# A change to a kernel

A Trainium2 kernel in raw Bass. Each change is traced through the code before it is run; then its result is given, and at the end why.

## The inputs

From the reference program:

~~~python
kernel_name = 'mk_seq_preln_d1_jaxref_r8_daf3a8'
~~~

The reference program's inputs, by name, type and shape:

~~~text
L0_attn_x: float32 [1, 2048, 256]
L0_attn_global_tokens: float32 [1, 16, 256]
L0_attn_ln_scale: float32 [256]
L0_attn_ln_bias: float32 [256]
L0_attn_Wq: float32 [256, 256]
L0_attn_Wk: float32 [256, 256]
L0_attn_Wv: float32 [256, 256]
L0_attn_Wo: float32 [256, 256]
L0_ffn_gate_w: float32 [64, 256]
L0_ffn_w_gate: float32 [64, 176, 256]
L0_ffn_w_up: float32 [64, 176, 256]
L0_ffn_w_down: float32 [64, 256, 176]
L0_ffn_sh_gate: float32 [352, 256]
L0_ffn_sh_up: float32 [352, 256]
L0_ffn_sh_down: float32 [256, 352]
~~~

## The kernel

This version passes the check below. Parts that the changes do not touch are left out, as marked.

~~~python
from contextlib import ExitStack
from itertools import groupby
import concourse.bass as bass
from concourse import mybir
F32 = mybir.dt.float32
BF16 = mybir.dt.bfloat16
I32 = mybir.dt.int32
U32 = mybir.dt.uint32
ALU = mybir.AluOpType
ACT = mybir.ActivationFunctionType
AX = mybir.AxisListType
P = 128
T, D = 2048, 256
NT = T // P
DC = D // P
H, HD, G, WIN = 16, 16, 16, 32
BLK = 64
NB = P // BLK
WK = WIN + BLK
NK = WK + G
RG = 4
NJ = H // RG
HV = HD + 1
EX, TOPK, F, FS = 64, 6, 176, 352
CAP = 2 * ((T * TOPK + EX - 1) // EX)
MAIN = 256
TPE = CAP // P
FT = F - P
W1C = 2 * P + 64 + FT
META = D
ROW = 272
ZW = 2176
ZN = EX * P * ROW // (P * ZW)
LN_EPS = 1e-5
SM_SCALE = float(HD) ** -0.5
# ... lines 36 to 41 stand in the diff
NPAIR = (NT - NL - NTL) // 2
NTP = NTL // 2
NQ = NT // 4
WARM = (10, 3, 2)
PIECES = ((0, 1), (1, 3), (4, 4), (8, 4), (12, 4))
NORMED = (0, 1, NQ, 2 * NQ)
BY_DVE = range(2, 6)
FSP = FC * P
AHEAD = 12
FIXED = UN
LEVELS = ((1, 128), (2, 124), (2, 120), (1, 116), (1, 112), (8, 108), (8, 104), (7, 100), (8, 96), (7, 92),
          (2, 88), (7, 84), (3, 80), (2, 76), (1, 72))
BY_RANK = [P] * FIXED + [h for n, h in LEVELS for _ in range(n)]
RUNS = ((0, 20), (44, EX), (20, 44))
RANKS = [r for first, end in RUNS for r in range(first, end)]
HALF = [BY_RANK[r] for r in RANKS]
KEY = 1 << 18
WSLOT = 2 * W1C + 2 * D
class Step:
    def __init__(self, off, i=None, coef=0):
        self.off, self.i, self.coef = off, i, coef
    def __add__(self, n):
        return Step(self.off + n, self.i, self.coef)
    def __sub__(self, n):
        return self + -n
    def times(self, per, n=0):
        const = per * self.off + n
        return const if self.i is None else self.i * (per * self.coef) + const
    def turn(self, per, n=0, ring=UN):
        const = per * (self.off // ring) + n
        return const if self.i is None else self.i * (per * self.coef // ring) + const
    @property
    def slot(self):
        return self.off % UN
    @property
    def odd(self):
        return self.off % 2
    def first(self, n=1):
        return self.i is None and self.off < n
def build(nc, x, glob, ln_s, ln_b, wq, wk, wv, wo, gate, w1, w2, shg, shu, shd, out):
    rows = nc.dram_tensor("expert_rows", (EX * CAP, ROW), F32, kind="Internal").ap()
    acc_b = nc.dram_tensor("acc_b", (T, D), F32, kind="Internal").ap()
    with ExitStack() as ctx:
        def sb(name, shape, dt=F32):
            return ctx.enter_context(nc.sbuf_tensor(name, shape, dt))
        def sem(name):
            return ctx.enter_context(nc.semaphore(name))
        def sem2(name, n=2):
            return [sem(f"{name}{j}") for j in range(n)]
        PS = ctx.enter_context(nc.psum_tensor("PS", [P, 8, 512], F32))
        passed = sem("passed")
        def hold(e, sm, value):
            e.wait_ge(sm, value)
            if not isinstance(value, int):
                e.sem_inc(passed, 1)
# ... lines 97 to 105 left out
        wq_s, wk_s, wv_s, wo_s = (sb(n, [P, DC, D]) for n in ("wq_s", "wk_s", "wv_s", "wo_s"))
# ... lines 107 to 109 left out
        shd_s = sb("shd_s", [P, 3, D])
        XN = sb("XN", [P, 2, D])
# ... lines 112 to 131 left out
        SMX = sb("SMX", [P, NT * D])
        SM = SMX[:, 0:2 * H * NK].rearrange("p (t h k) -> p t h k", t=2, h=H)
        XA = SMX[:, 0:NTL * D].rearrange("p (t d) -> p t d", t=NTL)
# ... lines 135 to 137 left out
        AO = sb("AO", [P, 2, D])
        AOT = sb("AOT", [P, 2, DC, P])
        X1 = sb("X1", [P, NT, D])
        XR = sb("XR", [P, UN, ROW])
# ... lines 142 to 145 left out
        etop = sb("etop", [P, TOPK])
# ... lines 147 to 151 left out
        hot = sb("hot", [P, 2, TOPK, EX], BF16)
        half = sb("half", [P, TOPK // 2, EX], BF16)
        hotp = sb("hotp", [P, TOPK, EX])
        M = sb("M", [P, 2, EX], BF16)
        Macc = sb("Macc", [P, EX], BF16)
        place = sb("place", [P, TOPK])
        over = sb("over", [P, TOPK])
        slotf = sb("slotf", [P, TOPK])
        slot = sb("slot", [P, UN, TOPK], I32)
        expert_col = sb("expert_col", [EX, P])
        tie = sb("tie", [EX, EX])
        room = sb("room", [1, EX])
        rank_at = sb("rank_at", [EX, EX])
        count_e = sb("count_e", [EX, 1])
        diag = sb("diag", [EX, EX])
        key_row = sb("key_row", [EX, EX])
        key_col = sb("key_col", [EX, 1])
        above = sb("above", [EX, EX])
        rank = sb("rank", [EX, 1])
        at_rank = sb("at_rank", [EX, EX])
        by_rank = sb("by_rank", [P, EX])
        ids = sb("ids", [1, EX], I32)
        excess = sb("excess", [1, EX])
        most = sb("most", [1, 1])
        spill = sb("spill", [1, 1])
        crowded = sb("crowded", [1, 1], I32)
        TH = sb("TH", [P, FC, P])
        SG1 = sb("SG1", [P, FC, P])
        SH = sb("SH", [P, FC, P])
        TH2 = sb("TH2", [P, FC, 2 * P])
        SG2 = sb("SG2", [P, FC, 2 * P])
        SH2 = sb("SH2", [P, FC, 2 * P])
        W1 = sb("W1", [P, UN, DC, W1C])
        W2 = sb("W2", [P, UN, 2, D])
# ... lines 186 to 197 stand in the diff
        VW_flat = VW[:, :, :, :, :].rearrange("p u n h v -> p (u n h v)")
        lent = [(XB_flat, k) for k in range(3)] + [(zero[:, :], 0)] + [(SMX[:, :], k) for k in range(3)] + [(VW_flat, 0)]
        def w1_home(j):
            if j < UN:
                return W1[:, j]
            flat, k = lent[j - UN]
            return flat[:, k * WSLOT:k * WSLOT + 2 * W1C].rearrange("p (c n) -> p c n", c=DC)
        def w2_home(j):
            if j < UN:
                return W2[:, j]
            flat, k = lent[j - UN]
            return flat[:, k * WSLOT + 2 * W1C:(k + 1) * WSLOT].rearrange("p (t d) -> p t d", t=2)
        W1S = [w1_home(j) for j in range(AHEAD)]
        W2S = [w2_home(j) for j in range(AHEAD)]
        gkv_loaded, wq_loaded = sem("gkv_loaded"), sem("wq_loaded")
        ln_loaded, wog_loaded = sem("ln_loaded"), sem("wog_loaded")
        ident_ready, mask_ready = sem("ident_ready"), sem("mask_ready")
        sh_loaded = sem("sh_loaded")
        init_done = sem("init_done")
        dconst = sem("dconst")
        zero_ready, tile_zeroed = sem("zero_ready"), sem2("tile_zeroed", TPE)
        glob_done, glob_evac, glob_values = sem("glob_done"), sem("glob_evac"), sem("glob_values")
        x_loaded = sem2("x_loaded", len(PIECES))
        dve_l = sem("dve_l")
# ... lines 222 to 228 left out
        vw_loaded = sem2("vw_loaded", UN)
# ... lines 230 to 232 left out
        ao_ready, x2_ready = sem("ao_ready"), sem("x2_ready")
        var_ready, rstd_ready = sem("var_ready"), sem("rstd_ready")
        x2t_done, x2t_evac = sem("x2t_done"), sem("x2t_evac")
        gate_done, pos_done = sem("gate_done"), sem("pos_done")
        gmax_ready, gexp_ready, topi_ready = sem("gmax_ready"), sem("gexp_ready"), sem("topi_ready")
        choice_ready, wts_ready = sem("choice_ready"), sem("wts_ready")
        m_ready, macc_ready = sem("m_ready"), sem("macc_ready")
        pos_read = sem("pos_read")
        token_ready = sem("token_ready")
        slot_ready, slot_stored = sem("slot_ready"), sem2("slot_stored", UN)
        cnt_done, order_const = sem("cnt_done"), sem("order_const")
        rank_ready, order_done, order_ready = sem("rank_ready"), sem("order_done"), sem("order_ready")
        routed = sem("routed")
        g_done, u_done = sem("g_done"), sem("u_done")
        tanh_ready, sg_ready = sem("tanh_ready"), sem("sg_ready")
        g2_done, u2_done, d2_done = sem("g2_done"), sem("u2_done"), sem("d2_done")
        th2_ready, sg2_ready, sh2_ready = sem("th2_ready"), sem("sg2_ready"), sem("sh2_ready")
        sh_mul, shd_done, sh_add = sem("sh_mul"), sem("shd_done"), sem("sh_add")
        b_ready, out_filled = sem("b_ready"), sem("out_filled")
        ew_loaded = sem2("ew_loaded", AHEAD)
        w2_doubled = sem("w2_doubled")
        idx_ready = sem("idx_ready")
        xg_loaded = sem2("xg_loaded", UN)
        dve_e = sem("dve_e")
        et_done, et_evac = sem("et_done"), sem("et_evac")
# ... lines 258 to 264 stand in the diff
        S_ps = PS[:, 0:4, 0:NJ * NK].rearrange("p g (j k) -> p g j k", j=NJ)
        SM_v = SM[:, :, :, :].rearrange("p t (g j) k -> p t g j k", g=RG)
        PT_ps = PS[0:NK, 0:4, :].rearrange("p g (j q) -> p g j q", j=NJ)
        AOT_ps = PS[:, 4, 0:D].rearrange("p (c q) -> p c q", c=DC)
        XT_ps = PS[:, 4, D:2 * D].rearrange("p (c q) -> p c q", c=DC)
        O_ps = PS[:, 4, 0:H * HV].rearrange("p (h v) -> p h v", h=H)
        X2T_ps = PS[:, 5, 0:D].rearrange("p (c q) -> p c q", c=DC)
        gate_ps = PS[:, 5, D:D + EX]
        pos_ps = PS[:, 5, D + EX:D + 2 * EX]
        cnt_ps = PS[:, 5, D + 2 * EX:D + 3 * EX]
        order_ps = PS[:, 5, 0:EX]
        sorted_ps = PS[0:1, 5, EX:2 * EX]
        down_ps = PS[:, 6, 0:D]
        V_ps = PS[:, 6, 0:D]
        WO_ps = PS[:, 6, D:2 * D]
        last_pos_ps = PS[:, 6, 0:EX]
        u_ps = PS[:, 6, 0:FSP].rearrange("p (f t) -> p f t", f=FC)
        Q_ps = PS[:, 7, 0:D].rearrange("p (c q) -> p c q", c=DC)
        K_ps = PS[:, 7, D:2 * D].rearrange("p (c q) -> p c q", c=DC)
        g_ps = PS[:, 7, 0:FSP].rearrange("p (f t) -> p f t", f=FC)
        LB, LP, LC, LD, LE, LF = 1, 2, 3, 4, 5, 6
        def steps(step):
            for j in range(max(LP + NT + NPAIR + 1, NT + LF)):
                step(j)
# ... lines 289 to 297 left out
        def pair_ps(first, h):
            n = (2 - h) * 2 * P
            return PS[:, first + h, 0:n].rearrange("p (f t) -> p f t", t=2 * P)
# ... lines 301 to 304 left out
        def in_flight(engine, step, even):
            if not even:
                for p in range(EX):
                    step(Step(p))
                return
            for p in range(AHEAD):
                step(Step(p))
            with engine.Fori(0, EX // AHEAD - 2) as i:
                for j in range(AHEAD):
                    step(Step(AHEAD + j, i, AHEAD))
            for p in range(AHEAD * (EX // AHEAD - 1), EX):
                step(Step(p))
        def rest_in_flight(engine, step):
            with engine.Fori(0, EX // AHEAD) as i:
                for j in range(AHEAD):
                    step(Step(EX + j, i, AHEAD))
            for p in range(EX + EX // AHEAD * AHEAD, 2 * EX):
                step(Step(p))
        def has(e, end):
            return e.i is not None or 0 <= e.off < end
        def even_half(e):
            return P
        def graded_half(e):
            return HALF[e.off]
        def moved(half):
# ... lines 330 to 337 stand in the diff
            return v[b * P:(b + n) * P, :].rearrange("(t p) d -> p t d", p=P)
        TAIL = (4, 7)
        NE = 3
        ctx.enter_context(nc.allow_low_precision(reason="whole numbers up to 16"))
        block = ctx.enter_context(nc.Block())
        def zero_piece(engine, t, k):
            dst = rows.rearrange("(e t p) r -> t e (p r)", t=TPE, p=P)[t].rearrange("e (h w) -> e h w", h=2)
            return engine.dma_start(dst[:, :, k * ZW:(k + 1) * ZW], zero[:, :])
        @block.sync
        def _(sp):
            def piece(q):
                t, n = PIECES[q]
                sp.dma_start(X1[:, t:t + n, :], x[t * P:(t + n) * P, :].rearrange("(t p) d -> p t d", p=P))\
                  .then_inc(x_loaded[q], 16)
            piece(0)
            sp.dma_start(lns[:, 0, :], ln_s).then_inc(ln_loaded, 16)
            sp.dma_start(lns[:, 1, :], ln_b).then_inc(ln_loaded, 16)
            for q in range(1, len(PIECES)):
                piece(q)
            chunk = "(c p) n -> p c n"
            for dst, src in ((wo_s, wo), (gate_s, gate)):
                sp.dma_start(dst[:, :, :], src.rearrange(chunk, p=P)).then_inc(wog_loaded, 16)
            sp.dma_start(shg_s[:, :, 0:FS], shg.rearrange(chunk, p=P)).then_inc(sh_loaded, 16)
            sp.dma_start(shu_s[:, :, 0:FS], shu.rearrange(chunk, p=P)).then_inc(sh_loaded, 16)
            sp.dma_start(shd_s[:, 0:2, :], shd[0:2 * P, :].rearrange(chunk, p=P)).then_inc(sh_loaded, 16)
            sp.dma_start(shd_s[0:FS - 2 * P, 2, :], shd[2 * P:FS, :]).then_inc(sh_loaded, 16)
            def weights(e, j):
                sp.dma_start(W1S[j], w1[bass.ds(e, 1)].rearrange("e p c n -> p (e c) n")).then_inc(ew_loaded[j], 16)
                sp.dma_start(W2S[j][:, 0, :], w2[bass.ds(e, 1), 0:P].rearrange("e p n -> p (e n)")).then_inc(ew_loaded[j], 16)
                sp.dma_start(W2S[j][0:FT, 1, :], w2[bass.ds(e, 1), P:F].rearrange("e p n -> p (e n)"))\
                  .then_inc(ew_loaded[j], 16)
            slots = rows.rearrange("(e s) r -> e s r", e=EX)
            def expert_rows(e, j, first, nt, half=P):
                h = moved(half)
                sp.dma_start(XG[0:h, j, 0:nt, :],
                             slots[bass.ds(e, 1), first:first + nt * h, :].rearrange("e (p t) r -> p (e t) r", t=nt))\
                  .then_inc(xg_loaded[j], 16)
            def expert(p):
                return sp.value_load(ids[0:1, bass.ds(p, 1)], min_val=0, max_val=EX - 1)
# ... lines 377 to 401 left out
            for j in range(FIXED, AHEAD - 2):
                weights(expert(j), j)
            full = sp.value_load(crowded[0:1, 0:1], min_val=0, max_val=T)
            with sp.If(full < 1):
                for p in range(EX - UN):
# ... lines 407 to 410 left out
                    if p < 2:
                        weights(expert(AHEAD - 2 + p), AHEAD - 2 + p)
                    if p + AHEAD < EX:
                        sp.wait_ge(dn_done, p + 1)
                        weights(expert(p + AHEAD), p % AHEAD)
            with sp.Else():
                for j in range(AHEAD - 2, AHEAD):
                    weights(expert(j), j)
                with sp.Fori(0, EX // AHEAD - 1) as i:
                    for j in range(AHEAD):
                        hold(sp, et_done, i * AHEAD + (j + 1))
                        hold(sp, idx_ready, i * AHEAD + (j + 1))
                        expert_rows(expert(i * AHEAD + (j + UN)), j % UN, 0, 2)
                        hold(sp, dn_done, i * AHEAD + (j + 1))
                        weights(expert(i * AHEAD + (j + AHEAD)), j)
                for p in range(EX - EX % AHEAD - AHEAD, EX - UN):
# ... lines 427 to 429 left out
                    if p + AHEAD < EX:
                        sp.wait_ge(dn_done, p + 1)
                        weights(expert(p + AHEAD), p % AHEAD)
                def rest(p, j):
                    hold(sp, idx_ready, p + (EX - UN + 1))
                    hold(sp, dn_done, p + (EX - UN + 1))
                    e = expert(p)
                    expert_rows(e, j % UN, MAIN, 1)
                    weights(e, j % AHEAD)
                with sp.Fori(0, EX // AHEAD) as i:
                    for j in range(AHEAD):
                        rest(i * AHEAD + j, EX + j)
                for p in range(EX - EX % AHEAD, EX):
# ... lines 443 to 453 left out
        def _(pe):
            def warm(n):
                for _ in range(n):
                    pe.matmul(PS[0:WK, 5, 0:P], ident[:, 0:WK], ident[:, :], start=True, stop=True)
            pe.wait_ge(ident_ready, 1)
            warm(WARM[0])
            def global_keys():
                pe.wait_ge(gkv_loaded, 16 * 3)
                for c in range(DC):
                    for d in range(DC):
                        mm = pe.matmul(PS[:, 0, c * G:(c + 1) * G], wk_s[:, d, c * P:(c + 1) * P], gT[:, d, :],
                                       start=(d == 0), stop=(d == DC - 1))
                mm.then_inc(glob_done, 1)
            def global_values():
                for d in range(DC):
                    mm = pe.matmul(PS[WK:NK, 5, 0:D], gT[:, d, :], wv_s[:, d, :], start=(d == 0), stop=(d == DC - 1),
# ... lines 470 to 485 left out
            def step(s):
# ... lines 487 to 514 left out
                if live(a):
# ... lines 516 to 530 left out
                    elif a < LP:
# ... lines 532 to 657 left out
            def pair_down(p):
# ... lines 659 to 664 left out
                for t in range(2):
                    for f in range(FC):
                        mm = pe.matmul(PS[:, ps, t * D:(t + 1) * D], hid[:, f, t * P:(t + 1) * P], shd_s[:, f, :],
# ... lines 668 to 769 left out
            full = pe.value_load(crowded[0:1, 0:1], min_val=0, max_val=T)
            def experts(nt, end, half):
                def rows_t(e):
                    h = half(e)
                    pe.wait_ge(xg_loaded[e.slot], e.turn(16, 16))
                    if not e.first(2):
                        pe.wait_ge(et_evac, e.times(1, -1))
                    for t in range(nt):
                        for d in range(DC):
                            mm = pe.transpose(PS[:, e.odd, d * MAIN + t * h:d * MAIN + (t + 1) * h],
                                              XG[0:h, e.slot, t, d * P:(d + 1) * P], ident[0:h, 0:h])
                    mm.then_inc(et_done, 1)
                def hidden(e):
                    j, q, n = home(e), e.odd, nt * half(e)
                    pe.wait_ge(ew_loaded[j], e.turn(48, 48, AHEAD))
# ... lines 785 to 787 left out
                    for u in range(2):
                        for d in range(DC):
                            mm = pe.matmul(PS[:, 2 + q, u * MAIN:u * MAIN + n], W1S[j][:, d, u * P:(u + 1) * P],
                                           XET[:, q, d, 0:n], start=(d == 0), stop=(d == DC - 1))
                    mm.then_inc(gu_done, 1)
                    for d in range(DC):
                        mm = pe.matmul(PS[0:W1C - 2 * P, TAIL[q], 0:n], W1S[j][:, d, 2 * P:W1C], XET[:, q, d, 0:n],
                                       start=(d == 0), stop=(d == DC - 1))
                    mm.then_inc(gt_done, 1)
                def down(e):
                    j, q, h = home(e), e.odd, half(e)
# ... lines 799 to 801 left out
                    if not e.first():
                        pe.wait_ge(y_ready, sums_before(e, nt))
                    c = slice(q * D, (q + 1) * D)
                    for t in range(nt):
                        pe.matmul(PS[0:h, 5 + t, c], HE[:, q, 0, t * h:(t + 1) * h], W2S[j][:, 0, :], start=True, stop=False)
                    for t in range(nt):
                        r = slice(64 * t, 64 * t + FT)
                        mm = pe.matmul(PS[0:h, 5 + t, c], HE[r, q, 1, t * h:(t + 1) * h], W2S[j][r, 1, :],
                                       start=False, stop=True)
                    mm.then_inc(dn_done, 1)
                def step(e):
                    if has(e + 1, end):
                        hidden(e + 1)
                    if has(e + 2, end):
# ... lines 816 to 847 left out
        def _(act):
# ... lines 849 to 863 left out
            def globals_in():
                act.wait_ge(glob_done, 1)
                gk = PS[:, 0, 0:DC * G].rearrange("p (c g) -> p c g", c=DC)
# ... lines 867 to 882 left out
            def queries_keys(a):
# ... lines 884 to 886 left out
                for e in range(2):
                    act.mul(QT[:, a % 2, :, :, e, :], Q_ps.rearrange("p c (k q) -> p c k q", k=NB), parity[:, e:e + 1])
# ... lines 889 to 895 left out
            def step(s):
                a, b1, b2, c, d1, d2, e1 = (s - k for k in (0, LB, LP, LC, LD, LE, LE))
                if s == LF + 1:
                    na = T // P * D // 4
# ... lines 900 to 952 left out
                if live(d1):
# ... lines 954 to 959 left out
                    act.activation(etop[:, :], top[:, 0:TOPK], ACT.Exp, bias=gmax[:, 0:1], accum_out=esum[:, 0:1])
# ... lines 961 to 975 left out
            def router_exps(d1):
# ... lines 977 to 979 left out
                act.activation(etop[:, :], top[:, 0:TOPK], ACT.Exp, bias=gmax[:, 0:1], accum_out=esum[:, 0:1])
# ... lines 981 to 990 left out
            pt_copies(B, 0)
            pt_copies(B, 2)
            router_exps(B - 2)
            pair_tanh(0)
            rows_out(B - 1)
            attended_out(B)
            router_exps(B - 1)
            pair_tanh(1)
            rows_out(B)
            router_exps(B)
            for p in range(2, NPAIR):
                pair_tanh(p)
            act.wait_ge(order_ready, 1)
            full = act.value_load(crowded[0:1, 0:1], min_val=0, max_val=T)
            def experts(nt, end, half):
                def silus(e):
                    q, n = e.odd, nt * half(e)
                    act.wait_ge(gu_done, e.times(1, 1))
                    if not e.first(2):
                        act.wait_ge(h_ready, e.times(2, -2))
                    act.activation(SL[:, q, 0, 0:n], PS[:, 2 + q, 0:n], ACT.Silu).then_inc(silu_ready, 1)
                    act.wait_ge(gt_done, e.times(1, 1))
                    act.activation(SL[0:FT, q, 1, 0:n], PS[0:FT, TAIL[q], 0:n], ACT.Silu).then_inc(silu_ready, 1)
                def weighted(e):
# ... lines 1015 to 1025 stand in the diff
                    act.copy(W2S[j][64:64 + FT, 1, :], W2S[j][0:FT, 1, :]).then_inc(w2_doubled, 1)
                def step(e):
                    if has(e + 1, end):
                        silus(e + 1)
                    weighted(e)
                    if nt == 2 and has(e + 2, end):
                        doubled(e + 2)
                if nt == 1:
                    silus(Step(EX))
                    rest_in_flight(act, step)
                    return
                doubled(Step(0))
                doubled(Step(1))
                silus(Step(0))
                in_flight(act, step, half is even_half)
            def closing():
                for p in range(NPAIR, NPAIR + NTP):
                    for h, fs in pair_halves():
                        act.wait_ge(g2_done, 2 * p + h + 1)
                        if p > NPAIR:
                            act.wait_ge(sh2_ready, 2 * (p - 1) + h + 1)
                        elif p > 0:
                            act.wait_ge(sg2_ready, 2 * (p - 1) + h + 1)
                        act.activation(TH2[:, fs, :], pair_ps(0, h), ACT.Silu).then_inc(th2_ready, 1)
            with act.If(full < 1):
# ... lines 1051 to 1058 left out
        def _(dve):
# ... lines 1060 to 1064 left out
            dve.tensor_reduce(parity[:, :], ident[:, :].rearrange("p (b e d) -> p e b d", e=2, d=HD), AX.XY, ALU.add)\
               .then_inc(dconst, 2)
            class Chain:
                def __init__(self, sem, s, per, base=0):
                    self.sem, self.s, self.per, self.n, self.base = sem, s, per, 0, base
                def __call__(self, ins, held=False):
# ... lines 1071 to 1073 left out
                    if held:
                        hold(dve, self.sem, value)
                    else:
                        dve.wait_ge(self.sem, value)
                def end(self):
# ... lines 1079 to 1090 left out
            def global_values():
                dve.wait_ge(glob_done, 2)
                for t in range(UN):
                    for k in range(NB):
                        i = dve.tensor_copy(VW[WK:NK, t, k, :, 0:HD], PS[WK:NK, 5, 0:D].rearrange("p (h v) -> p h v", h=H))
                i.then_inc(glob_values, 1)
            def clear():
                dve.memset(Macc[:, :], 0.0)
                dve.memset(ones[:, :], 1.0)
                dve.memset(XR[:, :, META:ROW], 0.0)
# ... lines 1101 to 1106 left out
            def link(ins):
                linked[0] += 1
                ins.then_inc(dve_l, 1)
                dve.wait_ge(dve_l, linked[0])
# ... lines 1111 to 1113 left out
            def residual(c):
# ... lines 1115 to 1118 left out
                signal(dve.scalar_tensor_tensor(out=x1, in0=x1, scalar=res_scale[:, c:c + 1], in1=WO_ps,
                                                op0=ALU.mult, op1=ALU.add), x1_ready, c + 1)
# ... lines 1121 to 1124 left out
                dve.tensor_scalar(veps[:, :], mv3[:, 1:2], LN_EPS, None, ALU.add).then_inc(var_ready, 1)
            def weights(d2):
                wts = XR[:, d2 % UN, META + TOPK:META + 2 * TOPK]
                dve.wait_ge(gexp_ready, d2 + 1)
                link(dve.scalar_tensor_tensor(out=wsum[:, :], in0=gsum[:, :], scalar=1e-20, in1=esum[:, :],
                                              op0=ALU.mult, op1=ALU.add))
                link(dve.reciprocal(winv[:, :], wsum[:, :]))
                dve.tensor_scalar(wts, etop[:, :], winv[:, 0:1], None, ALU.mult).then_inc(wts_ready, 1)
            def marks(d2, ps=pos_ps):
                dve.wait_ge(pos_done, d2 + 1)
                signal(dve.tensor_tensor(hotp[:, :, :], hot[:, d2 % 2],
                                         ps.unsqueeze(1).broadcast_to([P, TOPK, EX]), ALU.mult), pos_read, d2 + 1)
# ... lines 1137 to 1143 left out
            def slots(d2):
                link(dve.tensor_reduce(place[:, :], hotp[:, :, :], AX.X, ALU.add))
                link(dve.tensor_scalar(over[:, :], place[:, :], float(CAP - 1), float(BIG), ALU.is_gt, ALU.mult))
                link(dve.scalar_tensor_tensor(out=slotf[:, :], in0=XR[:, d2 % UN, META:META + TOPK], scalar=float(CAP),
                                              in1=place[:, :], op0=ALU.mult, op1=ALU.add))
                if d2 >= UN:
                    dve.wait_ge(slot_stored[d2 % UN], 96 * (d2 // UN))
                signal(dve.tensor_tensor(slot[:, d2 % UN, :], slotf[:, :], over[:, :], ALU.add), slot_ready, d2 + 1)
            def lists(d1):
                idx = XR[:, d1 % UN, META:META + TOPK]
                link(dve.tensor_copy(idx, topi[:, 0:TOPK]))
                if d1 >= 2:
                    dve.wait_ge(macc_ready, d1 - 1)
                n = TOPK // 2
                link(dve.tensor_tensor(hot[:, d1 % 2], iota_e[:, :].unsqueeze(1).broadcast_to([P, TOPK, EX]),
                                       idx.unsqueeze(2).broadcast_to([P, TOPK, EX]), ALU.is_equal))
                link(dve.tensor_tensor(half[:, :, :], hot[:, d1 % 2, 0:n, :], hot[:, d1 % 2, n:2 * n, :], ALU.add))
                link(dve.tensor_tensor(half[:, 0, :], half[:, 0, :], half[:, 1, :], ALU.add))
                signal(dve.tensor_tensor(M[:, d1 % 2, :], half[:, 0, :], half[:, 2, :], ALU.add), m_ready, d1 + 1)
            def rows(c):
# ... lines 1164 to 1167 left out
                dve.tensor_scalar(XR[:, c % UN, 0:D], X1[:, c, :], mv3[:, 0:1], rstd3[:, 0:1],
# ... lines 1169 to 1176 left out
            def step(s):
                b1, b2, c, d1, d2, e1, e2 = (s - k for k in (LB, LP, LC, LD, LE, LE, LF))
                if live(b1):
# ... lines 1180 to 1184 left out
                    for g in range(RG):
# ... lines 1186 to 1192 left out
                        dve.scalar_tensor_tensor(out=sm, in0=sp_, scalar=SM_SCALE,
                                                 in1=mk,
                                                 op0=ALU.mult, op1=ALU.add).then_inc(s_read, 1)
                if early(e2):
                    dve.wait_ge(shd_done, e2 + 1)
                    dve.scalar_tensor_tensor(out=X1[:, e2, :], in0=down_ps, scalar=res_shift[:, e2:e2 + 1], in1=X1[:, e2, :],
                                             op0=ALU.add, op1=ALU.add).then_inc(sh_add, 1)
                if live(b1):
                    for k in range(2):
# ... lines 1202 to 1205 left out
                        dve.tensor_reduce(smax[:, b1 % 2, h], SM[:, b1 % 2, h, :], AX.X, ALU.max, negate=True)\
                           .then_inc(max_ready, 1)
                if live(b1) and b1 + 2 in BY_DVE:
# ... lines 1209 to 1211 left out
                    dve.tensor_scalar(XN[:, n % 2, :], X1[:, n, :], scale1[:, n:n + 1], shift1[:, n:n + 1],
                                      ALU.mult, ALU.add).then_inc(xn_by_dve, 1)
# ... lines 1214 to 1221 left out
                if early(e1):
# ... lines 1223 to 1225 left out
                    dve.scalar_tensor_tensor(out=SG1[:, :, :], in0=TH[:, :, :], scalar=1.0, in1=g_ps,
                                             op0=ALU.add, op1=ALU.mult).then_inc(sg_ready, 1)
# ... lines 1228 to 1249 left out
            def pair_add(p):
                dve.wait_ge(d2_done, p + 1)
                for t in range(2):
                    b = NL + 2 * p + t
                    dve.scalar_tensor_tensor(out=X1[:, b, :], in0=PS[:, pair_home(p)[1], t * D:(t + 1) * D],
                                             scalar=res_shift[:, b:b + 1], in1=X1[:, b, :],
                                             op0=ALU.add, op1=ALU.add).then_inc(sh_add, 1)
            def pair_product(p):
                for h, fs in pair_halves():
# ... lines 1259 to 1261 left out
                    dve.scalar_tensor_tensor(out=SG2[:, fs, :], in0=TH2[:, fs, :], scalar=1.0, in1=pair_ps(0, h),
                                             op0=ALU.add, op1=ALU.mult).then_inc(sg2_ready, 1)
# ... lines 1264 to 1305 left out
            def ranks():
# ... lines 1307 to 1310 left out
                link(dve.tensor_reduce(count_e[:, :], diag[:, :], AX.X, ALU.add))
                link(dve.scalar_tensor_tensor(out=key_row[:, :], in0=cnt_ps[0:EX, :], scalar=float(EX), in1=tie[:, :],
                                              op0=ALU.mult, op1=ALU.add))
                link(dve.tensor_tensor(diag[:, :], key_row[:, :], eye, ALU.mult))
                link(dve.tensor_reduce(key_col[:, :], diag[:, :], AX.X, ALU.add))
                link(dve.tensor_scalar(above[:, :], key_row[:, :], key_col[:, 0:1], None, ALU.is_gt))
                link(dve.tensor_reduce(rank[:, :], above[:, :], AX.X, ALU.add))
                dve.tensor_scalar(at_rank[:, :], rank_at[:, :], rank[:, 0:1], None, ALU.is_equal).then_inc(rank_ready, 1)
            def order():
                dve.wait_ge(order_done, 1)
                link(dve.tensor_tensor(excess[:, :], sorted_ps, room[:, :], ALU.subtract))
                link(dve.tensor_reduce(most[:, :], excess[:, :], AX.X, ALU.max))
                link(dve.tensor_scalar(spill[:, :], most[:, :], 0.0, None, ALU.max))
                link(dve.tensor_copy(crowded[:, :], spill[:, :]))
                link(dve.tensor_copy(ids[:, :], order_ps[0:1, :]))
                dve.tensor_copy(by_rank[:, :], order_ps).then_inc(order_ready, 1)
            for p in range(3, NPAIR):
                if p == 3:
                    ranks()
                pair_product(p)
                if p == 3:
                    order()
                pair_hidden(p)
                if p < NPAIR - 1:
                    pair_add(p - 1)
            dve.wait_ge(order_ready, 1)
            full = dve.value_load(crowded[0:1, 0:1], min_val=0, max_val=T)
# ... lines 1338 to 1357 stand in the diff
                    n = nt * half(e)
                    dve.wait_ge(et_done, e.times(1, 1))
                    if not e.first(2):
                        dve.wait_ge(gt_done, e.times(1, -1))
                    dve.tensor_copy(XET[:, e.odd, :, 0:n],
                                    PS[:, e.odd, :].rearrange("p (c n) -> p c n", c=DC)[:, :, 0:n]).then_inc(et_evac, 1)
                def product(e):
                    q, n = e.odd, nt * half(e)
                    dve.wait_ge(silu_ready, e.times(2, 1))
                    if not e.first(2):
                        dve.wait_ge(dn_done, e.times(1, -1))
                    dve.tensor_tensor(HE[:, q, 0, 0:n], SL[:, q, 0, 0:n], PS[:, 2 + q, MAIN:MAIN + n], ALU.mult)\
                       .then_inc(h_ready, 1)
                def tail_products(e):
                    q, h = e.odd, half(e)
                    dve.wait_ge(silu_ready, e.times(2, 2))
                    for t in range(nt):
                        c = slice(t * h, (t + 1) * h)
                        i = dve.tensor_tensor(HE[64 * t:64 * t + FT, q, 1, c], SL[0:FT, q, 1, c],
                                              PS[64:64 + FT, TAIL[q], c], ALU.mult)
                    i.then_inc(h_ready, 1)
                def step(e):
                    if has(e + 1, end):
                        product(e + 1)
                    if has(e + 2, end):
                        rows_t(e + 2)
                    if has(e + 1, end):
# ... lines 1385 to 1405 left out
            def closing():
# ... lines 1407 to 1411 left out
                signal(dve.tensor_tensor(X1[:, NT - NTL:NT, :], XA[:, :, :], XB[:, 0:NTL, :], ALU.add), rest_summed, 1)
# ... lines 1413 to 1423 left out
        def _(pool):
            count = [0]
            def link(ins):
                count[0] += 1
                ins.then_inc(cst, 1)
                pool.wait_ge(cst, count[0])
# ... lines 1430 to 1436 left out
            def norms(first, n):
# ... lines 1438 to 1440 left out
                link(pool.tensor_scalar(vt1[:, r], var, 1.0 + LN_EPS, LN_EPS * LN_EPS, ALU.mult, ALU.add))
# ... lines 1442 to 1444 left out
            def residual_norms(first, n):
                r = slice(first, first + n)
                var, p = mv1[:, r, 1], power[:, 0:n]
                link(pool.tensor_scalar(rt2[:, r], var, LN_EPS, None, ALU.add))
                link(pool.tensor_tensor(rt1[:, r], rt2[:, r], p, ALU.pow))
                pool.tensor_tensor(res_shift[:, r], neg1[:, r], rt1[:, r], ALU.mult)
                pool.tensor_scalar(res_scale[:, r], rt1[:, r], 1.0, None, ALU.add).then_inc(res_ready, 1)
            norms(0, 1)
            pool.memset(tri[:, :], 1.0)
            link(pool.memset(mask[:, :, :], 0.0))
            for e in range(2):
                mk = mask[e * BLK:(e + 1) * BLK, :, 0:WK]
                link(pool.affine_select(out=mk, in_=mk, compare_op=ALU.is_gt, fill=NEG, base=0,
                                        pattern=[[0, NB], [1, WK]], channel_multiplier=-1))
                link(pool.affine_select(out=mk, in_=mk, compare_op=ALU.is_ge, fill=NEG, base=WIN,
                                        pattern=[[0, NB], [-1, WK]], channel_multiplier=1))
            pool.memset(mask[:, 0, 0:WIN], NEG).then_inc(mask_ready, 1)
            norms(1, NQ - 1)
            link(pool.affine_select(out=tri[:, :], in_=tri[:, :], compare_op=ALU.is_gt, fill=0.0, base=0,
                                    pattern=[[1, P]], channel_multiplier=-1))
            pool.wait_ge(zero_ready, 1)
            pool.wait_ge(wq_loaded, 16)
            pool.wait_ge(wog_loaded, 16 * 2)
            for k in range(ZN):
                zero_piece(pool, 0, k).then_inc(tile_zeroed[0], 16)
            norms(NQ, NQ)
            norms(2 * NQ, 2 * NQ)
            residual_norms(0, NQ)
            residual_norms(NQ, NT - NQ)
            for k in range(ZN):
                zero_piece(pool, 1, k).then_inc(tile_zeroed[1], 16)
            def order_constants():
                pool.iota(expert_col[:, :], pattern=[[0, P]], base=0, channel_multiplier=1, allow_small_or_imprecise_dtypes=True)
                link(pool.iota(tie[:, 0:FIXED], pattern=[[-1, FIXED]], base=FIXED, channel_multiplier=0,
                               allow_small_or_imprecise_dtypes=True))
                pool.tensor_scalar(tie[:, 0:FIXED], tie[:, 0:FIXED], float(KEY), None, ALU.mult)
                first = 0
                for h, run in groupby(HALF):
                    n = len(list(run))
                    pool.memset(room[:, first:first + n], 2.0 * h)
                    first += n
                first = 0
                for rank_0, end in RUNS:
                    n = end - rank_0
                    pool.iota(rank_at[:, first:first + n], pattern=[[1, n]], base=rank_0, channel_multiplier=0,
                              allow_small_or_imprecise_dtypes=True)
                    first += n
                pool.iota(tie[:, FIXED:EX], pattern=[[-1, EX - FIXED]], base=EX - 1 - FIXED, channel_multiplier=0,
                          allow_small_or_imprecise_dtypes=True).then_inc(order_const, 1)
            def step(s):
                b1, c, d1, d2 = s - LB, s - LC, s - LD, s - LE
                def root(c):
                    pool.wait_ge(var_ready, c + 1)
                    if c > 0:
                        pool.wait_ge(x2_ready, c)
                    pool.tensor_tensor(rstd3[:, :], veps[:, :], power[:, 0:1], ALU.pow).then_inc(rstd_ready, 1)
                if live(c) and c < NT - 1:
                    root(c)
                if s == LF + 3:
# ... lines 1504 to 1507 left out
                if live(d1):
                    if d1 >= UN:
                        pool.wait_ge(slot_stored[d1 % UN], 96 * (d1 // UN))
                    pool.tensor_copy(XR[:, d1 % UN, META + 2 * TOPK:META + 2 * TOPK + 1], token1[:, d1:d1 + 1])\
                        .then_inc(token_ready, 1)
                if live(d2):
# ... lines 1514 to 1517 left out
                    pool.tensor_tensor(Macc[:, :], Macc[:, :], M[:, d2 % 2, :], ALU.add).then_inc(macc_ready, 1)
# ... lines 1519 to 1521 left out
                    pool.wait_ge(wts_ready, d2 + 1)
                    pool.wait_ge(token_ready, d2 + 1)
                    if live(b1 + 1):
                        pool.wait_ge(s_done, 2 * (b1 + 2))
                    elif b1 >= NT:
                        pool.wait_ge(pv_done, RG * NT)
                    for k in range(TOPK):
                        if c == NT - 1 and k == TOPK // 2:
                            root(c)
                        pool.indirect_dma_start(rows, bass.IndirectOffsetOnAxis(ap=slot[:, d2 % UN, k:k + 1], axis=0),
                                                XR[:, d2 % UN, :], None, bounds_check=EX * CAP - 1,
                                                oob_is_err=False).then_inc(slot_stored[d2 % UN], 16)
            steps(step)
            for t in range(UN):
                pool.wait_ge(slot_stored[t], 96 * NT // UN)
            pool.sem_inc(routed, 1)
            def fill(b, n):
                pool.dma_start(tokens(out, b, n), X1[:, b:b + n, :]).then_inc(out_filled, 16)
            pool.wait_ge(x1_ready, NT)
            fill(NT - NTL, NTL)
            pool.wait_ge(sh_add, 2 * NQ)
            fill(0, 2 * NQ)
            pool.wait_ge(order_ready, 1)
            full = pool.value_load(crowded[0:1, 0:1], min_val=0, max_val=T)
# ... lines 1546 to 1559 stand in the diff
            def main_even(e):
                main(e, P)
            def main_graded(e):
                main(e, moved(HALF[e.off]))
# ... lines 1564 to 1577 stand in the diff
                pool.dma_start(piece(out), piece(acc_b), accum_op=ALU.add, max_dma_last_dim=4096).then_inc(folded, 16)
            with pool.If(full < 1):
                in_flight(pool, main_graded, False)
            with pool.Else():
                in_flight(pool, main_even, True)
                landed(2)
                rest_in_flight(pool, rest)
                landed(3)
            landed(2)
            pool.sem_inc(adds_closed, 1)
            fold()
            pool.wait_ge(folded, 16)
def kernel(**inputs):
    import numpy as _np
    import concourse.bacc as _bacc
    from concourse import mybir as _mybir
    from concourse.bass_utils import run_bass_kernel_spmd as _run
    a = {k: _np.asarray(v) for k, v in inputs.items()}
    wg = a["L0_ffn_w_gate"].transpose(0, 2, 1)
    wu = a["L0_ffn_w_up"].transpose(0, 2, 1)
    w1 = _np.zeros((EX, D, W1C), wg.dtype)
    w1[:, :, 0:P] = wg[:, :, 0:P]
    w1[:, :, P:2 * P] = wu[:, :, 0:P]
    w1[:, :, 2 * P:2 * P + FT] = wg[:, :, P:F]
    w1[:, :, 2 * P + 64:W1C] = wu[:, :, P:F]
    data = [
        ("x", a["L0_attn_x"].reshape(T, D)), ("glob", a["L0_attn_global_tokens"].reshape(G, D).T),
        ("ln_s", a["L0_attn_ln_scale"].reshape(DC, P).T), ("ln_b", a["L0_attn_ln_bias"].reshape(DC, P).T),
        ("wq", a["L0_attn_Wq"].T), ("wk", a["L0_attn_Wk"].T), ("wv", a["L0_attn_Wv"].T), ("wo", a["L0_attn_Wo"].T),
        ("gate", a["L0_ffn_gate_w"].T),
        ("w1", w1.reshape(EX, DC, P, W1C).transpose(0, 2, 1, 3)),
        ("w2", a["L0_ffn_w_down"].transpose(0, 2, 1)),
        ("shg", a["L0_ffn_sh_gate"].T), ("shu", a["L0_ffn_sh_up"].T), ("shd", a["L0_ffn_sh_down"].T),
# ... lines 1611 to 1617 left out
    args.append(nc.dram_tensor("out", (T, D), F32, kind="ExternalOutput").ap())
    build(nc, *args)
    r = _run(nc, [arrays], core_ids=[0])
    return r.results[0]["out"].reshape(1, T, D)
~~~

## The check

Each version is built for the chip and then run in the instruction-level simulator with its race detector on. The run must end, and the outputs must be finite and agree with the reference within bounds. A version can fail by a data race, a semaphore race, a deadlock, NaN or inf, wrong values, a read of memory that it has not written, or a refusal by the build. The simulator fills memory that was never written with NaN and refuses most reads of bytes that still belong to an earlier tile.

## Change 1, to the kernel above

~~~diff
--- before.py
+++ after.py
@@ -36,6 +36,7 @@
 NEG = -1e30
 BIG = 1 << 15
 UN = 4
+YS = 6
 FC = 3
 NL = 2
 NTL = 4
@@ -186,12 +187,12 @@
         XG = sb("XG", [P, UN, 2, ROW])
         XET = sb("XET", [P, 2, DC, MAIN])
         hit = sb("hit", [P, 2, TOPK])
-        wsel = sb("wsel", [P, UN, 2])
+        wsel = sb("wsel", [P, AHEAD, 2])
         lost = sb("lost", [P, 2])
-        dest = sb("dest", [P, UN, 2], I32)
+        dest = sb("dest", [P, AHEAD, 2], I32)
         SL = sb("SL", [P, 2, 2, MAIN])
         HE = sb("HE", [P, 2, 2, MAIN])
-        YE = sb("YE", [P, UN, 2, D])
+        YE = sb("YE", [P, YS, 2, D])
         zero = sb("zero", [P, ZW])
         XB = sb("XB", [P, NT, D])
         XB_flat = XB[:, :, :].rearrange("p t d -> p (t d)")
@@ -258,7 +259,7 @@
         gu_done, gt_done = sem("gu_done"), sem("gt_done")
         silu_ready, h_ready = sem("silu_ready"), sem("h_ready")
         dn_done, y_ready = sem("dn_done"), sem("y_ready")
-        y_stored = sem2("y_stored", UN)
+        y_stored = sem2("y_stored", YS)
         adds_closed, rest_loaded, rest_summed = sem("adds_closed"), sem("rest_loaded"), sem("rest_summed")
         folded, out_stored = sem("folded"), sem("out_stored")
         cst = sem("cst")
@@ -330,8 +331,12 @@
             return (half + 15) // 16 * 16
         def home(e):
             return e.off % AHEAD
+        def y_home(e):
+            return e.off % YS
+        def y_uses(j, end=EX):
+            return (end - 1 - j) // YS + 1
         def adds_before(e, nt):
-            return e.turn(32) if nt == 2 else e.turn(16, 16 * EX // UN)
+            return e.turn(32, 0, YS) if nt == 2 else e.turn(16, 16 * y_uses(y_home(e)), YS)
         def sums_before(e, nt):
             return e.times(2) if nt == 2 else e.times(1, EX)
         def tokens(v, b, n):
@@ -1015,11 +1020,11 @@
                     h = half(e)
                     act.wait_ge(dn_done, e.times(1, 1))
                     act.wait_ge(idx_ready, e.times(1, 1))
-                    if not e.first(UN):
-                        act.wait_ge(y_stored[e.slot], adds_before(e, nt))
+                    if not e.first(YS):
+                        act.wait_ge(y_stored[y_home(e)], adds_before(e, nt))
                     for t in range(nt):
-                        act.mul(YE[0:h, e.slot, t, :], PS[0:h, 5 + t, e.odd * D:(e.odd + 1) * D],
-                                wsel[0:h, e.slot, t:t + 1]).then_inc(y_ready, 1)
+                        act.mul(YE[0:h, y_home(e), t, :], PS[0:h, 5 + t, e.odd * D:(e.odd + 1) * D],
+                                wsel[0:h, home(e), t:t + 1]).then_inc(y_ready, 1)
                 def doubled(e):
                     j = home(e)
                     act.wait_ge(ew_loaded[j], e.turn(48, 48, AHEAD))
@@ -1338,20 +1343,22 @@
             def experts(nt, end, half):
                 def choices(e):
                     h = moved(half(e))
-                    j = e.slot
+                    j, k = e.slot, home(e)
                     link = Chain(dve_e, e, NE)
                     dve.wait_ge(xg_loaded[j], e.turn(16, 16))
-                    if not e.first(UN):
-                        dve.wait_ge(y_stored[j], adds_before(e, nt))
-                    idx, wts = (XG[0:h, j, 0:nt, META + k * TOPK:META + (k + 1) * TOPK] for k in range(2))
+                    if nt == 1:
+                        dve.wait_ge(y_stored[y_home(e)], adds_before(e, nt))
+                    elif not e.first(AHEAD):
+                        dve.wait_ge(y_stored[y_home(e)], e.turn(32, -32, YS))
+                    idx, wts = (XG[0:h, j, 0:nt, META + n * TOPK:META + (n + 1) * TOPK] for n in range(2))
                     token = XG[0:h, j, 0:nt, META + 2 * TOPK]
                     hh = hit[0:h, 0:nt, :]
                     which = e if nt == 2 else e - EX
                     link(dve.scalar_tensor_tensor(out=hh, in0=idx, scalar=by_rank[0:h, bass.ds(which.times(1), 1)], in1=wts,
                                                   op0=ALU.is_equal, op1=ALU.mult))
-                    link(dve.tensor_reduce(wsel[0:h, j, 0:nt], hh, AX.X, ALU.add))
+                    link(dve.tensor_reduce(wsel[0:h, k, 0:nt], hh, AX.X, ALU.add))
                     link(dve.tensor_scalar(lost[0:h, 0:nt], token, 0.0, float(BIG), ALU.is_equal, ALU.mult))
-                    dve.scalar_tensor_tensor(out=dest[0:h, j, 0:nt], in0=lost[0:h, 0:nt], scalar=-1.0, in1=token,
+                    dve.scalar_tensor_tensor(out=dest[0:h, k, 0:nt], in0=lost[0:h, 0:nt], scalar=-1.0, in1=token,
                                              op0=ALU.add, op1=ALU.add).then_inc(idx_ready, 1)
                     link.end()
                 def rows_t(e):
@@ -1546,14 +1553,14 @@
             def added(e, target, nt, h):
                 for t in range(nt):
                     hold(pool, y_ready, sums_before(e, nt) + (t + 1))
-                    pool.indirect_dma_start(target, bass.IndirectOffsetOnAxis(ap=dest[0:h, e.slot, t:t + 1], axis=0),
-                                            YE[0:h, e.slot, t, :], None, bounds_check=T - 1, oob_is_err=False,
-                                            compute_op=ALU.add).then_inc(y_stored[e.slot], 16)
+                    pool.indirect_dma_start(target, bass.IndirectOffsetOnAxis(ap=dest[0:h, home(e), t:t + 1], axis=0),
+                                            YE[0:h, y_home(e), t, :], None, bounds_check=T - 1, oob_is_err=False,
+                                            compute_op=ALU.add).then_inc(y_stored[y_home(e)], 16)
             def main(e, h):
                 hold(pool, idx_ready, e.times(1, 1))
                 if not e.first(2):
                     before = e - 2
-                    hold(pool, y_stored[before.slot], before.turn(32, 32))
+                    hold(pool, y_stored[y_home(before)], before.turn(32, 32, YS))
                 elif e.odd:
                     pool.wait_ge(out_filled, 16 * 3)
                 added(e, out if e.odd else acc_b, 2, h)
@@ -1564,14 +1571,15 @@
             def rest(e):
                 hold(pool, idx_ready, e.times(1, 1))
                 before = e - 1
-                hold(pool, y_stored[before.slot], before.turn(16, 16 * EX // UN + 16))
+                hold(pool, y_stored[y_home(before)], before.turn(16, 16 * y_uses(y_home(before)) + 16, YS))
                 added(e, acc_b, 1, P)
             pool.wait_ge(sh_add, 3 * NQ)
             fill(2 * NQ, NQ)
             pool.wait_ge(b_ready, 16)
             def landed(nt):
-                for j in range(UN):
-                    pool.wait_ge(y_stored[j], 16 * nt * EX // UN)
+                for j in range(YS):
+                    uses = y_uses(j) if nt == 2 else y_uses(j, 2 * EX)
+                    pool.wait_ge(y_stored[j], 16 * (uses + y_uses(j)))
             def fold():
                 def piece(v):
                     return v[0:(NT - NTL) * P, :].rearrange("(p n) d -> p (n d)", p=P).rearrange("p (k w) -> p k w", w=4 * D)
~~~

### Trace

1. Hunks in order.
 - Adds `YS = 6`.
 - `wsel` and `dest` grow from 4 to 12 slots, `YE` from 4 to 6.
 - `y_stored` becomes six semaphores.
 - New `y_home`, `y_uses`; `adds_before` uses ring 6.
 - ACT `weighted` writes `YE[.., y_home(e)]` and reads `wsel[.., home(e)]`.
 - DVE `choices` writes `wsel`/`dest` at `home(e)`, with a later reuse wait.
 - Pool `added`, `main`, `rest`, `landed` take the new indices and counts.

2. Ring arithmetic inside loops. A loop step is `Step(AHEAD + j, i, AHEAD)`. `turn(per, n, 6)` gives `per*(off//6) + n + i*(per*12//6)`. For e=29 (off 17, i=1), `turn(32,0,6)` = 32*2+64 = 128, and 29//6 = 4 uses before it, 4*32 = 128. Twelve divides by 6, so `off % 6` and `off % 12` stay constant over trips. Closed.

3. Is the `YE` slot free when ACT rewrites it? `weighted` waits `y_stored[y_home(e)]` for `adds_before(e, nt)` unless `e.first(YS)`. e=6 waits slot 0 at 32, both adds of e=0. e=63 waits slot 3 at 32*10 = 320, uses 3,9,...,57, ten of them. Each use's DMAs are issued only after ACT passed this wait, so two uses of a slot never mix on one semaphore. The Trainium skill on DMA asks for the full count with one semaphore per in-flight slot, and that is kept.

4. Is `dest`/`wsel` reuse covered in the main pass? Slot `home(e)` was last used by e-12, which has the same `y_home`. The wait is `e.turn(32, -32, YS)`: e=12 gives 64-32 = 32, the adds of e=0. e=47 gives 7*32-32 = 192, six uses of slot 5 (5..35), so 35 = 47-12 has landed. Those DMAs follow `y_ready`, hence ACT's read of `wsel` is also past. The steps that skip the wait are 0..11, all first uses. Closed.

5. Second pass counts. `y_uses` gives 11,11,11,11,10,10, total 64. Rest e=64 is slot 4: 16*10+16*10 = 320 = 32*10. e=66 is slot 0: 16*11+16*11 = 352 = 32*11. e=127 is slot 1: 16*21+16*11 = 512 = 352 + ten rest uses (67..121)*16. `choices` with nt=1 waits for e-6, which covers e-12 on the same slot. `rest` at e=64 waits on before=63: slot 3, 160+176+16 = 352, its main total. `landed(2)` asks 352 or 320; `landed(3)` asks slot 0 for 16*(22+11) = 528 = 352+11*16. All agree.

6. Could a new cycle of waits appear? The DVE wait used to name e-4, now e-12 (main) or e-6 (rest); ACT's wait moved from e-4 to e-6. Each wait names an earlier event than before, so no new cycle arises. In the main pass XG's reload is held by `et_done` and `idx_ready` on SP, not by the moved wait. `hit` and `lost` remain on DVE under the `link` chain.

7. Pool order on the two targets. `main` waits for e-2: e=8 has before=6, slot 0, turn(32,32,6) = 64, both uses of slot 0 (0 and 6). Adds to one target stay in turn. The names `j, k` and the generator's `n` do not clash.

8. Space: `YE` grows 4096 bytes, `wsel` and `dest` 64 each, 4224 in all per partition. The full total cannot be formed because several allocations are left out. Printed buffers come to roughly 168 KB against about 208 KiB usable; nothing printed shows an overflow.

9. Who writes the bytes of the new slots 4 and 5 before the first read? In the graded branch `weighted` has `h = half(e)` and writes `YE[0:h, y_home(e), t, :]`, with `half` = `HALF[e.off]`. Pool runs `main(e, moved(HALF[e.off]))`, and `moved` returns `(half + 15) // 16 * 16`. Writer and reader thus use different row counts.

10. `BY_RANK` is `[P] * FIXED` with FIXED = UN = 4, then (1,128), (2,124), and so on. `RUNS` begins with (0, 20), so HALF[0..3] = 128, HALF[4] = 128, HALF[5] = 124, HALF[6] = 124. Before the change, slots 0..3 were first written by experts 0..3, all 128 rows; e=5 then used slot 1, and its rows 124..127 held old finite data from e=1.

11. After the change e=4 first writes slot 4, all 128 rows. e=5 first writes slot 5, rows 0..123 only. `added` for e=5 has h = moved(124) = 128 and its source is `YE[0:128, 5, t, :]`. Rows 124..127 of slot 5, both t, have no printed writer before it. Later users of slot 5 (11, 17, ...) have HALF 108 and smaller, so they never fill these rows either.

12. Does the destination hide this? The graded branch runs when `crowded` is 0, so expert 5 has at most 2*124 rows; rows 124..127 of XG are zeroed slots with token 0, and `dest` becomes BIG-1, beyond `bounds_check=T - 1`. The value would be dropped, so sums stay right. The source access pattern still covers never-written bytes, which the simulator holds as NaN. No initialisation of `YE` is printed; the DVE clearing lines 1101 to 1106 are left out. The even branch writes all 128 rows and would not show this.

13. Weighing: ring counts, reuse waits and order all close. The one fault on printed lines is the source read of `YE[124:128, 5]` by expert 5's accumulate DMA in the graded branch, on every schedule once that branch is taken. The forecast is a refused read of unwritten memory, with doubt from dropped destinations and from unseen initialisation.

Verdict before the run: it reads memory that it has not written, or goes out of bounds (chance of passing: 35 in 100).

### Result

The version read memory that it had not written, or went out of bounds.

~~~text
RuntimeError: Attempt to read data for sbuf tensor YE (id: 104) accessed memory that's partially uninitialized
~~~

## Trying a fix

Step 11 found this fault: the message's `YE` is read by expert 5's accumulate DMA in slot 5, where rows 124 to 127 have no writer. The id 104 adds nothing. Those rows need finite bytes before that read; the new ring can stay.

~~~diff
--- before.py
+++ after.py
@@ -1104,4 +1104,5 @@
                 dve.memset(ones[:, :], 1.0)
                 dve.memset(XR[:, :, META:ROW], 0.0)
+                dve.memset(YE[96:P, YS - 1, :, :], 0.0)
                 dve.memset(shg_s[:, :, FS:FSP], 0.0)
                 dve.memset(shu_s[:, :, FS:FSP], 0.0)
~~~

The memset fills both halves of slot 5 in rows 96 to 127. Vector's later `idx_ready` increments order it before ACT's write and Pool's DMA of expert 5. Slots 0 to 4 are first written in all 128 rows, and later users of slot 5 move at most 112. No count or space changes. The remaining doubt is a later fault that this early refusal hid. Chance of passing: 87 in 100.

The patched version passed the check.

The run bears out that slot 5 alone had rows that were read without a first write. The patch cures the read: rows 124 to 127 become defined, while the sums stay as before (the patched version was not run on a chip). The ring of six stays whole. The memset stands in `clear`, whose call is in left-out lines, so that it comes in time rests on the pass. The forecast's "at most 112" holds in the graded branch; the even one moves 128. Letting Pool pass `HALF[e.off]` without `moved` is another place by the code, not run.

## Why change 1 failed

The rule is the checker's: a DMA's source read in SBUF that touches never-written bytes is refused, whatever becomes of the value read. Before the change the two row counts differed as well, but with four slots experts 0 to 3 had each written all 128 rows of their slot, so the extra rows held old finite data. By the code a chip would lose nothing, since `bounds_check=T - 1` drops those rows; the chip case is not run.

The trace in hindsight. The forecast was right; steps 9 to 11 decided it and hold.

The failing run settles step 12's two doubts: no left-out line had initialised those rows in time, and a dropped destination does not excuse the source read. It also settles step 8, whose "roughly 168 KB" is more than the printed declarations come to (about 154 KB after the change), with the rest hidden: the build found space. Step 6 on the reload of `XG` rested partly on left-out lines of the graded branch, and the patched version's pass shows no fault there.

To carry over. When a ring of buffers gains slots, and a writer can cover fewer rows than its reader, find the first user of each new slot and check that it, or an initialisation, writes every row the reader covers.
